# A change to a kernel

A Trainium2 kernel in raw Bass. Each change is traced through the code before it is run; then its result is given, and at the end why.

## The inputs

From the reference program:

~~~python
kernel_name = 'mk_seq_preln_d4_jaxref_r8_61da82'
~~~

The reference program's inputs, by name, type and shape:

~~~text
L0_attn_x: float32 [4, 512, 128]
L0_attn_Wq: float32 [128, 128]
L0_attn_Wk: float32 [128, 128]
L0_attn_Wv: float32 [256, 128]
L0_attn_Wg: float32 [256, 128]
L0_attn_Wgk1: float32 [32, 128]
L0_attn_Wgk2: float32 [128, 32]
L0_attn_bgk2: float32 [128]
L0_attn_Wout: float32 [128, 256]
L0_attn_rms_w: float32 [64]
L0_ffn_w_gate: float32 [16, 128]
L0_ffn_w1_e: float32 [16, 64, 128]
L0_ffn_w3_e: float32 [16, 64, 128]
L0_ffn_w2_e: float32 [16, 128, 64]
L0_ffn_w1_s: float32 [128, 128]
L0_ffn_w3_s: float32 [128, 128]
L0_ffn_w2_s: float32 [128, 128]
L1_attn_q_a: float32 [16, 128, 64]
L1_attn_q_b: float32 [16, 64, 8]
L1_attn_k_a: float32 [16, 128, 64]
L1_attn_k_b: float32 [16, 64, 8]
L1_attn_v_w: float32 [128, 128]
L1_attn_v_b: float32 [128]
L1_attn_o_w: float32 [128, 128]
L1_attn_o_b: float32 [128]
L1_ffn_up: float32 [8, 256, 128]
L1_ffn_gate: float32 [8, 256, 128]
L1_ffn_down: float32 [8, 128, 256]
L1_ffn_router: float32 [8, 128]
L1_ffn_w_up_s: float32 [256, 128]
L1_ffn_w_gate_s: float32 [256, 128]
L1_ffn_w_down_s: float32 [128, 256]
L2_attn_ln1_g: float32 [128]
L2_attn_ln1_b: float32 [128]
L2_attn_ln2_g: float32 [128]
L2_attn_ln2_b: float32 [128]
L2_attn_ca_sub_w: float32 [2, 384, 128]
L2_attn_ca_Wl_w: float32 [1, 2]
L2_attn_ca_W_w: float32 [384, 128]
L2_attn_ca_B_w: float32 [384, 128]
L2_attn_ca_sub_b: float32 [2, 384]
L2_attn_ca_Wl_b: float32 [1, 2]
L2_attn_ca_W_b: float32 [384]
L2_attn_ca_B_b: float32 [384]
L2_attn_cp_sub_w: float32 [2, 128, 128]
L2_attn_cp_Wl_w: float32 [1, 2]
L2_attn_cp_W_w: float32 [128, 128]
L2_attn_cp_B_w: float32 [128, 128]
L2_attn_cp_sub_b: float32 [2, 128]
L2_attn_cp_Wl_b: float32 [1, 2]
L2_attn_cp_W_b: float32 [128]
L2_attn_cp_B_b: float32 [128]
L2_attn_cf_sub_w: float32 [2, 512, 128]
L2_attn_cf_Wl_w: float32 [1, 2]
L2_attn_cf_W_w: float32 [512, 128]
L2_attn_cf_B_w: float32 [512, 128]
L2_attn_cf_sub_b: float32 [2, 512]
L2_attn_cf_Wl_b: float32 [1, 2]
L2_attn_cf_W_b: float32 [512]
L2_attn_cf_B_b: float32 [512]
L2_attn_cm_sub_w: float32 [2, 128, 512]
L2_attn_cm_Wl_w: float32 [1, 2]
L2_attn_cm_W_w: float32 [128, 512]
L2_attn_cm_B_w: float32 [128, 512]
L2_attn_cm_sub_b: float32 [2, 128]
L2_attn_cm_Wl_b: float32 [1, 2]
L2_attn_cm_W_b: float32 [128]
L2_attn_cm_B_b: float32 [128]
L2_ffn_w1_w: float32 [512, 128]
L2_ffn_w1_s: float32 [512]
L2_ffn_w2_w: float32 [512, 128]
L2_ffn_w2_s: float32 [512]
L2_ffn_h1_w: float32 [512, 512]
L2_ffn_h1_s: float32 [512]
L2_ffn_h2_w: float32 [512, 512]
L2_ffn_h2_s: float32 [512]
L2_ffn_w3_w: float32 [128, 512]
L2_ffn_w3_s: float32 [128]
L3_attn_Wq: float32 [1024, 128]
L3_attn_bq: float32 [1024]
L3_attn_Wk: float32 [1024, 128]
L3_attn_bk: float32 [1024]
L3_attn_Wv: float32 [1024, 128]
L3_attn_bv: float32 [1024]
L3_attn_Wo: float32 [128, 1024]
L3_attn_bo: float32 [128]
L3_ffn_wg: float32 [128, 8]
L3_ffn_w1: float32 [8, 128, 512]
L3_ffn_b1: float32 [8, 512]
L3_ffn_w2: float32 [8, 512, 128]
L3_ffn_b2: float32 [8, 128]
~~~

## The kernel

This version passes the check below. Parts that the changes do not touch are left out, as marked.

~~~python
from contextlib import ExitStack
import concourse.bass as bass
from concourse import mybir
import numpy as np
STAGES = (0, 1, 2, 3, 4, 5, 6, 7)
ALU = mybir.AluOpType
ACT = mybir.ActivationFunctionType
AX = mybir.AxisListType
F32 = mybir.dt.float32
F32R = mybir.dt.float32r
BF16 = mybir.dt.bfloat16
U32 = mybir.dt.uint32
P = 128
B, S, D = 4, 512, 128
TPC = S // P
NT = B * TPC
# ... lines 17 to 24 left out
class Steps:
    def __init__(self, eng, sem, base, total):
        self.eng, self.sem, self.base, self.total, self.n = eng, sem, base, total, 0
# ... lines 28 to 36 left out
    def end(self):
        assert self.n == self.total, (self.sem, self.n, self.total)
class Shared:
    def __init__(self, nc, ctx, weights, extra):
# ... lines 41 to 43 left out
        self.ident = ctx.enter_context(nc.sbuf_tensor("ident", [P, P], F32))
# ... lines 45 to 66 left out
    def spare(self, ctx, name, stage, n):
# ... lines 68 to 73 left out
        return ctx.enter_context(self.nc.sbuf_tensor(name, [P, n], F32))[:, :]
# ... lines 75 to 91 left out
class LayerNorm:
    def __init__(self, sh, ctx, tag, ps=None, src=None, keep=None, affine=None, split=False):
# ... lines 94 to 98 left out
        self.sh, self.ps, self.keep, self.affine = sh, ps, keep, affine
        self.src = sh.x if src is None else src
        sb = lambda n, shape: ctx.enter_context(nc.sbuf_tensor(f"{tag}_{n}", shape, F32))
        sem = lambda n: sh.sem(f"{tag}_{n}")
        self.stats = sb("ln_stats", [P, NT, 6])
# ... lines 104 to 111 left out
    def vector(self, dve):
        nc = self.sh.nc
        for t in range(NT):
            nc.vector.bn_stats(self.stats[:, t, :], self.src[:, t, :]).then_inc(self.s_stats, 1)
            if t >= 1:
                dve.wait_ge(self.s_stats, t)
                nc.vector.bn_aggr(self.mv[:, t - 1, :], self.stats[:, t - 1, :]).then_inc(self.s_mv, 1)
        dve.wait_ge(self.s_stats, NT)
        nc.vector.bn_aggr(self.mv[:, NT - 1, :], self.stats[:, NT - 1, :]).then_inc(self.s_mv, 1)
# ... lines 121 to 128 left out
    def stats_of(self, dve, c):
        nc = self.sh.nc
        for t in range(c * TPC, (c + 1) * TPC):
            nc.vector.bn_stats(self.stats[:, t, :], self.src[:, t, :]).then_inc(self.s_stats, 1)
        for t in range(c * TPC, (c + 1) * TPC):
            dve.wait_ge(self.s_stats, t + 1)
            nc.vector.bn_aggr(self.mv[:, t, :], self.stats[:, t, :]).then_inc(self.s_mv, 1)
    def scaled(self, dve, c):
# ... lines 137 to 152 left out
    def rstd_of(self, pool, c):
        nc = self.sh.nc
        ts = slice(c * TPC, (c + 1) * TPC)
        pool.wait_ge(self.s_mv, (c + 1) * TPC)
        nc.gpsimd.tensor_scalar(self.rstd[:, ts], self.mv[:, ts, 1], LN_EPS, 1.0,
                                ALU.add, ALU.mult).then_inc(self.s_eps, 1)
        pool.wait_ge(self.s_eps, c + 1)
        nc.gpsimd.tensor_tensor(self.rstd[:, ts], self.rstd[:, ts], self.sh.mhalf[:, ts],
                                ALU.pow).then_inc(self.s_rstd, 1)
    def turned(self, pe, c, ps=None):
# ... lines 163 to 171 left out
    def copied(self, act, c, ps=None):
        nc = self.sh.nc
        act.wait_ge(self.s_T, c + 1)
        dst, ps = self.sh.xnT[:, c * S:(c + 1) * S], self.ps[c % 2][:, :] if ps is None else ps
        if self.split:
            nc.scalar.copy(self.hi[:, c * S:(c + 1) * S], ps).then_inc(self.s_hi, 1)
# ... lines 178 to 193 left out
class SplitWeights:
# ... lines 195 to 200 left out
    def scalar(self, which=None):
        for n in which or range(len(self.pieces)):
            self.nc.scalar.copy(self.parts[n][0][:, :], self.pieces[n]).then_inc(self.s_hi, 1)
# ... lines 204 to 208 left out
def ranks(nc, st, rank, s, before, gt, eq, parts=(0, 1, 2)):
# ... lines 210 to 232 left out
def gated_linear_attention(sh, stage, heads=4, dk=32, dv=64, rank=32, gate_norm=32.0, rms_eps=1e-5):
    nc, w, tag = sh.nc, sh.w(stage), f"s{stage}"
    E, W = heads * dv, P // TPC
# ... lines 236 to 239 left out
    with ExitStack() as ctx:
        sb = lambda m, shape, dt=F32: ctx.enter_context(nc.sbuf_tensor(f"{tag}_{m}", shape, dt))
        sem = lambda m: sh.sem(f"{tag}_{m}")
        bank = lambda m, n=1: ctx.enter_context(nc.psum_tensor(f"{tag}_{m}", [P, n, S], F32))
        odd = [bank(f"odd_jobs{i}")[:, 0, :] for i in range(2)]
        ps_a, ps_o = bank("pair_products", heads), bank("o", 2)
        ln = LayerNorm(sh, ctx, tag, [ps_o[:, 0, :], ps_o[:, 1, :]])
# ... lines 247 to 253 left out
        pairs = sb("pairs", [P, TPC, heads, P])
# ... lines 255 to 262 left out
        later, below = sb("later", [P, W]), sb("below", [P, W])
# ... lines 264 to 267 left out
        s_const, s_mask = sem("constants_made"), sem("mask_steps")
# ... lines 269 to 328 left out
        def _(pool):
            nc.gpsimd.iota(it[:, :], pattern=[[1, W]], base=0, channel_multiplier=0).then_inc(s_const, 1)
            nc.gpsimd.iota(ij[:, :], pattern=[[0, W]], base=0, channel_multiplier=1).then_inc(s_const, 1)
            ln.rstd_of(pool, 0)
            nc.gpsimd.memset(qx[:, 0, :, :], 0.0).then_inc(s_cleared, 1)
            nc.gpsimd.memset(tri[:, :], 1.0 / gate_norm).then_inc(s_const, 1)
            nc.gpsimd.memset(state[:, :], 0.0).then_inc(s_const, 1)
            pool.wait_ge(s_const, 4)
            nc.gpsimd.affine_select(out=tri[:, :], in_=tri[:, :], compare_op=ALU.is_ge, fill=0.0, base=0,
                                    pattern=[[1, P]], channel_multiplier=-1).then_inc(s_const, 1)
# ... lines 339 to 343 left out
            nc.gpsimd.memset(pairs[:, :, :, :], 0.0).then_inc(s_const, 1)
# ... lines 345 to 380 left out
        def _(pe):
# ... lines 382 to 458 left out
            def states(c):
                half = lambda i: ps_o[:, i // 2, (i % 2) * E:(i % 2 + 1) * E]
# ... lines 461 to 508 left out
            pe.wait_ge(s_const, 6)
# ... lines 510 to 537 left out
        def _(act):
            act.wait_ge(sh.wsem[stage], 16)
            def project(c):
# ... lines 541 to 543 left out
                nc.scalar.copy(gk[:, :], odd_bank("gk", c)[0:rank, :]).then_inc(s_gk, 1)
# ... lines 545 to 550 left out
                for h in range(heads):
                    rows = slice(h * dk, (h + 1) * dk)
                    nc.scalar.activation(qx[rows, c % 2, h, :], odd_bank("q", c)[rows, :], ACT.Copy,
                                         scale=dk ** -0.5).then_inc(s_qx, 1)
                nc.scalar.activation(qT[:, c % 2, :], odd_bank("q", c), ACT.Copy, scale=dk ** -0.5).then_inc(s_qk, 1)
                act.wait_ge(s_proj, c * 3 + 3)
                nc.scalar.copy(kT[:, c % 2, :], odd_bank("k", c)).then_inc(s_qk, 1)
            def softplus(c):
                act.wait_ge(s_abs, c + 1)
                nc.scalar.activation(soft[:, :], soft[:, :], ACT.Exp, scale=-1.0).then_inc(s_e, 1)
                act.wait_ge(s_e, c + 1)
                nc.scalar.activation(soft[:, :], soft[:, :], ACT.Ln, bias=1.0).then_inc(s_soft, 1)
            def sums(c):
# ... lines 564 to 567 left out
                nc.scalar.copy(b[:, c % 2, :], odd_bank("b", c)).then_inc(s_bs, 1)
# ... lines 569 to 585 left out
            def rects(c):
# ... lines 587 to 591 left out
                nc.scalar.copy(by_bank[0:64, :, :, 64:P], cut(0, 64, place[64])).then_inc(s_rect, 1)
                for k in (0, 64):
                    nc.scalar.copy(by_bank[k:k + 32, :, :, k + 32:k + 64], cut(k, 32, place[32])).then_inc(s_rect, 1)
            def to_end(c):
# ... lines 596 to 598 left out
                nc.scalar.copy(kdec[:, :, :].rearrange("p i d -> p (i d)"), odd_bank("kd", c)).then_inc(s_kd, 1)
            def windows(c):
                act.wait_ge(s_step, (c + 1) * LOW)
                for k in range(TPC):
                    rows = slice(k * W, (k + 1) * W)
                    nc.scalar.copy(pairs[rows, :, :, rows], near[rows, c % 2, :, :, :]).then_inc(s_win, 1)
# ... lines 605 to 610 left out
            def turned_o(c):
# ... lines 612 to 614 left out
                for k in range(2):
                    nc.scalar.copy(ogT[:, k, :], ps_o[:, k, :]).then_inc(s_ogTs, 1)
# ... lines 617 to 656 left out
        def _(dve):
            def make_masks():
                mk = Steps(dve, s_mask, 0, 7 + 3 * len(low))
                dve.wait_ge(s_const, 2)
# ... lines 661 to 674 left out
            def gate_input(c):
                dve.wait_ge(s_zp, c + 1)
                nc.vector.tensor_tensor(by_chunk(z[:, :]), by_chunk(odd_bank("z", c)),
                                        w["bgk2"].unsqueeze(1).broadcast_to([P, TPC, P]), ADD).then_inc(s_z, 1)
# ... lines 679 to 687 left out
            def scaled(c, levels):
# ... lines 689 to 754 left out
            def update(c, i):
# ... lines 756 to 760 left out
                if n == 0:
                    dve.wait_ge(s_const, 4)
# ... lines 763 to 772 left out
            def mean_square(c):
# ... lines 774 to 776 left out
                nc.vector.tensor_reduce(ss[:, :], by_head(sq[:, :, :]), AX.X, ADD).then_inc(s_sum, 1)
                dve.wait_ge(s_sum, c + 1)
                nc.vector.tensor_scalar(ss[:, :], ss[:, :], 1.0 / dv, rms_eps, MUL, ADD).then_inc(s_ss, 1)
            def gated(c):
# ... lines 781 to 783 left out
                nc.vector.tensor_tensor(by_head(og[:, :, :]),
                                        ps_o[:, :, :].rearrange("p k (i h e) -> p (k i h) e", h=heads, e=dv),
                                        rrms[:, :].unsqueeze(2).broadcast_to([P, TPC * heads, dv]), MUL).then_inc(s_on, 1)
# ... lines 787 to 844 left out
def route_groups(nc, st, part, s, comb, before, gt, eq, small, groups=4, top_groups=2, top=4):
# ... lines 846 to 854 left out
    masked, rank, total = region(0, e), region(1, e), region(2, 1)
# ... lines 856 to 882 left out
def routed_ffn(sh, stage, n_exp, f_exp, f_shared, score_func, route, part_steps):
# ... lines 884 to 888 left out
    total = B * units
    K, LAG, DEEP = 3 * n_exp, 3, 4
    with ExitStack() as ctx:
        sb = lambda n, shape, dt=F32: ctx.enter_context(nc.sbuf_tensor(f"{tag}_{n}", shape, dt))
        sem = lambda n: sh.sem(f"{tag}_{n}")
        bank = lambda n, shape=(P, S), dt=F32: ctx.enter_context(nc.psum_tensor(f"{tag}_{n}", list(shape), dt))
# ... lines 895 to 900 left out
        ln = LayerNorm(sh, ctx, tag, [ps_comb[0], ps_yT], split=True)
# ... lines 902 to 917 left out
        pick = sb("pick", [P, n_exp], BF16)
        sel = sb("sel", [P, units - n_shared, P], BF16)
        before = sb("before", [P, n_exp, n_exp], BF16)
# ... lines 921 to 940 left out
        def _(pool):
            nc.gpsimd.memset(pick[:, :], 0.0).then_inc(s_pick, 1)
# ... lines 943 to 963 left out
        def _(pe):
            pe.wait_ge(sh.wsem[stage], 16)
            def logits(first, n):
                pe.wait_ge(ln.ready, first + n)
# ... lines 968 to 1046 left out
        def _(act):
# ... lines 1048 to 1058 left out
            def high(n):
# ... lines 1060 to 1062 left out
                nc.scalar.copy(hid_hi[:, n % DEEP, :], hidden[:, n % DEEP, :]).then_inc(s_hi, 1)
            def take_y(c):
# ... lines 1065 to 1067 left out
                nc.scalar.copy(yT[:, :], ps_yT[:, :]).then_inc(s_yT, 1)
            for n in range(total):
                c, u = divmod(n, units)
                if u == n_shared:
                    act.wait_ge(s_partsT, c + 1)
                    nc.scalar.copy(combT[:, :], ps_combT).then_inc(s_combT, 1)
# ... lines 1074 to 1085 left out
        def _(dve):
# ... lines 1087 to 1105 left out
            nc.vector.tensor_copy(sel[:, :, :].rearrange("p u f -> p (u f)").rearrange("p (e f) -> p e f", e=n_exp),
                                  pick[:, :].unsqueeze(2).broadcast_to([P, n_exp, f_exp])).then_inc(s_sel, 1)
# ... lines 1108 to 1140 left out
def ternary_ffn(sh, stage, hid=512):
    nc, w, tag = sh.nc, sh.w(stage), f"s{stage}"
    n = hid // P
    with ExitStack() as ctx:
        sb = lambda m, shape, dt=F32: ctx.enter_context(nc.sbuf_tensor(f"{tag}_{m}", shape, dt))
        sem = lambda m: sh.sem(f"{tag}_{m}")
        bank = lambda m, shape=(P, S): ctx.enter_context(nc.psum_tensor(f"{tag}_{m}", list(shape), F32))
# ... lines 1148 to 1151 left out
        ln = LayerNorm(sh, ctx, tag, ps_t, split=True)
# ... lines 1153 to 1236 left out
        def _(act):
# ... lines 1238 to 1241 left out
            for c in range(B):
                for f in range(n):
                    act.wait_ge(s_up, c * n + f + 1)
                    nc.scalar.activation(silu[:, f % 2, :], ps_a[f % 2][:, :], ACT.Silu,
                                         scale=w["w1_s"][:, f:f + 1]).then_inc(s_silu, 1)
# ... lines 1247 to 1250 left out
                for s_sum, first, ps, out, scale, s_out in ((s_p1, 1, ps_a, h1, w["h1_s"], s_h1),
                                                            (s_p2, 0, ps_b, h2, w["h2_s"], s_h2)):
                    for f in range(n):
                        act.wait_ge(s_sum, first + c * n + f + 1)
                        if s_out is s_h2 and f == 0:
                            act.wait_ge(s_y, 1 + c)
                        nc.scalar.activation(out[:, f, :], ps[f % 2][:, :], ACT.Gelu,
                                             scale=scale[:, f:f + 1]).then_inc(s_out, 1)
# ... lines 1259 to 1294 left out
QUADS = H8 // 4
# ... lines 1296 to 1323 left out
def causal_plan():
    plan, total = [], B * QUADS
# ... lines 1326 to 1337 left out
def causal_attention(sh, stage, ctx, ln, probs, p1, p2, po, pm, wst, qk_bias, s_wst, wv, wo, v_bias, o_bias, scale,
# ... lines 1339 to 1341 left out
    sb = lambda m, shape, dt=F32: ctx.enter_context(nc.sbuf_tensor(f"{tag}_{m}", shape, dt))
# ... lines 1343 to 1360 left out
    s_max, s_neg, s_maxT, s_sub = sem("scores_for_max"), sem("max_done"), sem("max_transposed"), sem("max_in_stack")
# ... lines 1362 to 1367 left out
    plan = causal_plan()
    odd = [item for item in plan if item[0] in ("q", "k", "maxT", "v", "oT", "y")]
    block = ctx.enter_context(nc.Block())
    def emptied(item):
# ... lines 1372 to 1374 left out
        return {"maxT": s_sub, "v": s_v32, "oT": s_oTs, "y": s_x}[what], n + 1
# ... lines 1376 to 1381 left out
    def _(pool):
# ... lines 1383 to 1396 left out
        for c in range(B):
            ts = slice(c * TPC, (c + 1) * TPC)
            nc.gpsimd.tensor_tensor(resid[:, ts, :], resid[:, ts, :],
                                    o_bias.unsqueeze(1).broadcast_to([P, TPC, D]), ALU.add).then_inc(s_bias, 1)
# ... lines 1401 to 1420 left out
    def _(pe):
# ... lines 1422 to 1429 left out
        def project(item):
            what, q = item
            c, g = divmod(q, QUADS)
# ... lines 1433 to 1442 left out
        def scores_for_max(q, u):
# ... lines 1444 to 1446 left out
            if m >= 2:
                pe.wait_ge(s_neg, m - 1)
# ... lines 1449 to 1453 left out
        def max_transposes(item):
            q = item[1]
            odd_bank(item)
            pe.wait_ge(s_neg, UNITS * (q + 1))
            for i in range(TPC):
                last = nc.tensor.transpose(pm[:, i * P:(i + 1) * P],
                                           wide[:, q % 2, i, :, :].rearrange("p x r -> p (x r)"), sh.ident[:, :])
            last.then_inc(s_maxT, 1)
# ... lines 1462 to 1472 left out
        def pv(q, j):
            c, g = divmod(q, QUADS)
# ... lines 1475 to 1487 left out
        def turn(q):
            pe.wait_ge(s_oq, q + 1)
            for i in range(TPC):
                last = nc.tensor.transpose(po[:, i * P:(i + 1) * P], oq[:, i * P:(i + 1) * P], sh.ident[:, :])
            last.then_inc(s_turn, 1)
        def turn_out(item):
            odd_bank(item)
            pe.wait_ge(s_norm, QUADS * (item[1] + 1))
            for i in range(TPC):
                last = nc.tensor.transpose(pm[:, i * P:(i + 1) * P], o[:, i, :], sh.ident[:, :])
# ... lines 1498 to 1503 left out
        for item in plan:
# ... lines 1505 to 1511 left out
            elif item[0] == "maxT":
# ... lines 1513 to 1515 left out
            elif item[0] == "pv":
                pv(*item[1:])
# ... lines 1518 to 1524 left out
    def _(act):
        before_scalar(act)
        act.wait_ge(s_setup, SETUP)
        for item in plan:
            if item[0] in ("q", "k"):
# ... lines 1530 to 1534 left out
                nc.scalar.activation(low[:, k, :], pm[:, :], ACT.Identity, bias=low_bias[:, k, g:g + 1],
                                     scale=sel[:, k:k + 1]).then_inc(s_low, 1)
            elif item[0] == "exp_done":
# ... lines 1538 to 1542 left out
                if r < 4:
                    nc.scalar.activation(probs[:, q % 2, r, :], p2[n % 2][:, :], ACT.Exp, scale=scale).then_inc(s_exp, 1)
                else:
                    half = slice((r - 4) * S, (r - 3) * S)
                    nc.scalar.activation(probs[:, q % 2, 4, half].rearrange("p (b n) -> p b n", b=2),
                                         p2[n % 2][:, :].rearrange("p (b n) -> p b n", b=2)[:, :, 0:2 * P],
                                         ACT.Exp, scale=scale).then_inc(s_exp, 1)
            elif item[0] == "pv_done":
                act.wait_ge(s_pv, item[1] + 1)
                nc.scalar.copy(oq[:, :], po[:, :]).then_inc(s_oq, 1)
            elif item[0] == "oT_done":
                act.wait_ge(s_oT, item[1] + 1)
                nc.scalar.copy(oT, pm[:, :]).then_inc(s_oTs, 1)
    @block.vector
    def _(dve):
# ... lines 1558 to 1566 left out
        if qk_bias is None:
            st.did(nc.vector.memset(bias[:, 0, :], 0.0))
            st.then(nc.vector.tensor_copy(bias[:, 1, :], one[:, :].broadcast_to([P, QUADS])))
        else:
            st.did(nc.vector.tensor_copy(bias[:, 0, :], qk_bias[:, 0:QUADS]))
            st.then(nc.vector.tensor_tensor(bias[:, 1, :], qk_bias[:, QUADS:2 * QUADS],
                                            one[:, :].broadcast_to([P, QUADS]), ALU.add))
# ... lines 1574 to 1580 left out
        for item in plan:
# ... lines 1582 to 1588 left out
            elif item[0] == "v_done":
# ... lines 1590 to 1593 left out
                nc.vector.tensor_tensor(v32[:, c % 2, :, :, 0:HD8],
                                        pm[:, :].rearrange("p (i h d) -> p i h d", i=TPC, h=H8),
                                        v_bias.rearrange("p (h d) -> p h d", h=H8).unsqueeze(1).broadcast_to(
                                            [P, TPC, H8, HD8]), ALU.add).then_inc(s_v32, 1)
            elif item[0] == "max":
# ... lines 1599 to 1601 left out
                if u == 0 and q >= 2:
                    dve.wait_ge(s_maxT, q - 1)
                for x, i, at in max_units(u):
                    n = (i + 1) * P
                    last = nc.vector.tensor_tensor_reduce(out=junk[:, m % 2, at:at + n], in0=p1[m % 2][:, at:at + n],
                                                          in1=mask[:, S - n:S], scale=1.0, scalar=-3.0e38,
                                                          op0=ALU.add, op1=ALU.max,
                                                          accum_out=wide[:, q % 2, i, x, 24:25])
                last.then_inc(s_neg, 1)
            elif item[0] == "less":
                q = item[1]
                dve.wait_ge(s_maxT, q + 1)
                rows = stacks[0][:, q % SLOTS, :]
                nc.vector.tensor_tensor(rows, rows.bitcast(F32), pm[:, :], ALU.subtract).then_inc(s_sub, 1)
            elif item[0] == "norm":
                q = item[1]
                c, g = divmod(q, QUADS)
# ... lines 1619 to 1624 left out
                nc.vector.tensor_tensor(
                    o[:, :, 32 * g:32 * g + 32].rearrange("p t (x d) -> p t x d", x=4), quad[:, :, :, 0:HD8],
                    recip[:, :, :].unsqueeze(3).broadcast_to([P, TPC, 4, HD8]), ALU.mult).then_inc(s_norm, 1)
# ... lines 1628 to 1634 left out
def low_rank_attention(sh, stage):
    nc, w, tag = sh.nc, sh.w(stage), f"s{stage}"
    R = 64
    with ExitStack() as ctx:
        bank = lambda m, shape=(P, S): ctx.enter_context(nc.psum_tensor(f"{tag}_{m}", list(shape), F32))
        p1 = [bank(f"for_max{i}") for i in range(2)]
        p2 = [bank(f"scores{i}", (P, 1024)) for i in range(2)]
        po, pm = bank("pv"), bank("odd_jobs")
        wst = ctx.enter_context(nc.sbuf_tensor(f"{tag}_w_stacked", [P, 2, H8, 4, HD8], F32))
        s_zero, s_prod, s_weff = (sh.sem(f"{tag}_{m}") for m in ("w_cleared", "factors_multiplied", "weff_ready"))
        ln = LayerNorm(sh, ctx, tag, p1)
# ... lines 1646 to 1655 left out
        def factors_scalar(act):
            act.wait_ge(s_zero, 1)
            for k in range(2):
                act.wait_ge(s_prod, k + 1)
                nc.scalar.copy(wst[:, k, :, 0:3, :], p2[k][:, 0:D].rearrange("p (h d) -> p h d", h=H8).unsqueeze(
                    2).broadcast_to([P, H8, 3, HD8])).then_inc(s_weff, 1)
# ... lines 1662 to 1676 left out
def generated_attention(sh, stage):
    nc, w, tag = sh.nc, sh.w(stage), f"s{stage}"
    width = sum(n for _, n in L2_SEGMENTS)
    with ExitStack() as ctx:
        bank = lambda m, shape=(P, S): ctx.enter_context(nc.psum_tensor(f"{tag}_{m}", list(shape), F32))
# ... lines 1682 to 1684 left out
        po, pm = bank("pv"), bank("odd_jobs")
# ... lines 1686 to 1690 left out
        ln = LayerNorm(sh, ctx, tag, p1, src=sh.hs, affine=(w["ln1_g"], w["ln1_b"]))
# ... lines 1692 to 1706 left out
        def tanh_scalar(act):
# ... lines 1708 to 1710 left out
            for k, (name, m) in enumerate(L2_SEGMENTS):
                for i, sub in enumerate((w["sub0"], sub1)):
                    nc.scalar.activation(sub[:, at:at + m], sub[:, at:at + m], ACT.Identity,
                                         scale=w["a"][:, 2 * k + i:2 * k + i + 1]).then_inc(s_mix, 1)
# ... lines 1715 to 1720 left out
            for k in range(2):
                nc.scalar.copy(wst[:, k, :, 0:3, :], gen["ca_w"][:, k * D:(k + 1) * D].rearrange(
                    "p (h d) -> p h d", h=H8).unsqueeze(2).broadcast_to([P, H8, 3, HD8])).then_inc(s_wst, 1)
# ... lines 1724 to 1740 left out
def generated_mlp(sh, stage, hid=512):
# ... lines 1742 to 1744 left out
    with ExitStack() as ctx:
        sb = lambda m, shape, dt=F32: ctx.enter_context(nc.sbuf_tensor(f"{tag}_{m}", shape, dt))
        sem = lambda m: sh.sem(f"{tag}_{m}")
        bank = lambda m, shape=(P, S): ctx.enter_context(nc.psum_tensor(f"{tag}_{m}", list(shape), F32))
# ... lines 1749 to 1751 left out
        ln = LayerNorm(sh, ctx, tag, ps_t, src=sh.hs, affine=(w["ln2_g"], w["ln2_b"]))
# ... lines 1753 to 1757 left out
        def _(pool):
            for c in range(B):
                ln.rstd_of(pool, c)
            for c in range(B):
                pool.wait_ge(ln.s_xn, (c + 1) * TPC)
                ts = slice(c * TPC, (c + 1) * TPC)
                nc.gpsimd.tensor_tensor(sh.x[:, ts, :], sh.x[:, ts, :],
                                        gen["cm_b"].unsqueeze(1).broadcast_to([P, TPC, D]), ALU.add).then_inc(s_bias, 1)
# ... lines 1766 to 1799 left out
        def _(dve):
            dve.sem_inc(s_x, 1)
            ln.stats_of(dve, 0)
            for c in range(B):
                if c + 1 < B:
                    ln.stats_of(dve, c + 1)
                ln.scaled(dve, c)
            for c in range(B):
                dve.wait_ge(s_bias, c + 1)
                dve.wait_ge(s_y, 1 + c + 1)
                nc.vector.tensor_tensor(sh.x[:, tiles(c), :], sh.x[:, tiles(c), :], ps_y[0][:, :, :],
                                        ALU.add).then_inc(s_x, 1)
def generated_block(sh, stage):
    nc = sh.nc
    with ExitStack() as ctx:
        sh.hs = ctx.enter_context(nc.sbuf_tensor("hs", [P, NT, D], F32))
# ... lines 1816 to 1843 stand in the diff
    PAIRS, NV = heads // 2, 2 * TPC
    SLOTS = 3
    WEIGHTS = ("wq", "wk", "wv")
    with ExitStack() as ctx:
        sb = lambda m, shape, dt=F32: ctx.enter_context(nc.sbuf_tensor(f"{tag}_{m}", shape, dt))
        sem = lambda m: sh.sem(f"{tag}_{m}")
        bank = lambda m, n=1: ctx.enter_context(nc.psum_tensor(f"{tag}_{m}", [P, n, S], F32))
        pj = [bank(f"odd_jobs{i}")[:, 0, :] for i in range(2)]
        p1, p2 = bank("for_max", 2), bank("scores", 2)
        both = bank("pv_and_sums", 2)
        po, ps_sum = both[:, 0, :], both[:, 1, :]
        ln = LayerNorm(sh, ctx, tag)
        w_hi, w_lo = ({m: sb(f"{m}_{part}", [P, heads * dh], F32R) for m in WEIGHTS} for part in ("hi", "lo"))
        x_hi, x_lo = (sb(f"xnT_{m}", [P, 2, S], F32R) for m in ("hi", "lo"))
# ... lines 1858 to 1864 stand in the diff
        added = [w[m].rearrange("p (x n) -> p x n", x=2) for m in ("wq", "wk")]
        acc = sh.xnT[:, :].rearrange("p (g x n) -> p g x n", g=2, x=2)
        recip = sb("recip", [P, S])
        bo = sb("bo", [P, D])
        oT = sh.spare(ctx, f"{tag}_oT", stage, PAIRS * S).rearrange("p (k n) -> p k n", n=S)
        s_const = sem("constants_made")
        s_whi, s_wlo = sem("w_hi_ready"), sem("w_lo_ready")
# ... lines 1872 to 1874 left out
        s_max, s_neg, s_maxT = sem("scores_for_max"), sem("max_done"), sem("max_transposed")
        s_mrow = sem("max_rows_ready")
# ... lines 1877 to 1881 left out
        plan = full_plan(PAIRS)
        odd = [item for item in plan if item[0] in ("ln", "proj", "maxT", "v", "out")]
        fills = {item: k for k, item in enumerate(odd)}
        chunks = [(m, half) for half in range(2) for m in WEIGHTS]
        split_at = {chunk: k + 1 for k, chunk in enumerate(chunks)}
        block = ctx.enter_context(nc.Block())
        def emptied(item):
# ... lines 1889 to 1891 left out
            if what == "proj":
                return s_lo, 2 * item[1] + item[2] + 1
            if what == "maxT":
                return s_mrow, item[1] + 1
# ... lines 1896 to 1898 left out
        def max_bank(g, j):
            return both if g == 0 and j % 2 else p1
# ... lines 1901 to 1908 left out
        def _(pool):
            def add_bias(c):
# ... lines 1911 to 1913 left out
                nc.gpsimd.tensor_tensor(sh.x[:, ts, :], sh.x[:, ts, :],
                                        bo[:, :].unsqueeze(1).broadcast_to([P, TPC, D]), ALU.add).then_inc(s_bias, 1)
            def low_weights(k):
                m, half = chunks[k]
                at = slice(half * S, (half + 1) * S)
                pool.wait_ge(s_whi, k + 1)
                nc.gpsimd.tensor_tensor(w_lo[m][:, at], w[m][:, at], w_hi[m][:, at].bitcast(F32),
                                        ALU.subtract).then_inc(s_wlo, 1)
            pool.wait_ge(sh.wsem[stage], 16)
            nc.gpsimd.memset(negmax[:, :, :, :], 0.0).then_inc(s_const, 1)
            ln.rstd_of(pool, 0)
# ... lines 1925 to 1940 stand in the diff
                    nc.gpsimd.tensor_tensor(added[half], probs[:, g % 2, 2 * half, :, :],
                                            probs[:, g % 2, 2 * half + 1, :, :], ALU.add).then_inc(s_added, 1)
                pool.wait_ge(s_added, 2 * g + 2)
                if g >= 2:
# ... lines 1945 to 1953 stand in the diff
        def _(pe):
            pe.wait_ge(sh.wsem[stage], 16)
            for k in range(PAIRS):
                last = nc.tensor.matmul(po[:, 0:D], w["bv"][:, k:k + 1].broadcast_to([P, P]),
                                        w["wo"][:, k * D:(k + 1) * D], start=(k == 0), stop=(k == PAIRS - 1))
            last.then_inc(s_bvo, 1)
            def odd_bank(item):
                k = fills[item]
                if k >= 2:
                    pe.wait_ge(*emptied(odd[k - 2]))
                return pj[k % 2]
            for item in plan:
# ... lines 1966 to 1968 left out
                elif what == "proj":
                    _, g, k = item
                    c, n = divmod(g, PAIRS)
# ... lines 1972 to 1977 left out
                elif what == "v":
                    _, c, u = item
                    i, half = divmod(u, 2)
                    ps = odd_bank(item)
                    pe.wait_ge(s_wlo, split_at["wv", half])
                    pe.wait_ge(s_xlo, c + 1)
                    rows, at = slice(i * P, (i + 1) * P), slice(half * S, (half + 1) * S)
                    split_product(ps, (x_hi[:, c % 2, rows], x_lo[:, c % 2, rows]),
                                  (w_hi["wv"][:, at], w_lo["wv"][:, at])).then_inc(s_v, 1)
                elif what == "max":
# ... lines 1988 to 1990 left out
                    if g or j > 1:
                        pe.wait_ge(s_neg, TPC * g + j - (g == 0))
                    if (g, j) == (0, 1):
                        pe.wait_ge(s_bo, 1)
                    for x in range(2):
                        rows = slice(x * dh, (x + 1) * dh)
                        last = nc.tensor.matmul(max_bank(g, j)[:, x, :], hi[0][rows, g % SLOTS, j * P:(j + 1) * P],
                                                hi[1][rows, g % SLOTS, :], start=True, stop=True)
                    last.then_inc(s_max, 1)
                elif what == "maxT":
# ... lines 2001 to 2010 stand in the diff
                    if j == 0:
                        pe.wait_ge(s_lo, 2 * g + 2)
                        pe.wait_ge(s_mrow, g + 1)
                        pe.wait_ge(s_const, 5)
                    if g or j:
                        pe.wait_ge(s_exp, TPC * g + j)
                    for part in range(4):
                        for x in range(2):
                            rows = slice(x * dh, (x + 1) * dh)
                            kp, qp = ((hi[1][rows, slot, at], hi[0][rows, slot, :]),
                                      (lo[1][rows, slot, at], hi[0][rows, slot, :]),
                                      (hi[1][rows, slot, at], lo[0][rows, slot, :]),
                                      (pick[rows, :], mrow[rows, g % 2, :]))[part]
                            last = nc.tensor.matmul(p2[:, x, :], kp, qp, start=(part == 0), stop=(part == 3))
                    last.then_inc(s_sc, 1)
                elif what == "pv":
                    _, g, j = item
                    c, n = divmod(g, PAIRS)
# ... lines 2029 to 2033 left out
                    if j == 0 and not g:
                        pe.wait_ge(s_neg, TPC)
                    for x in range(2):
                        last = nc.tensor.matmul(po[x * dh:(x + 1) * dh, :],
                                                v[:, c % 2, j, (2 * n + x) * dh:(2 * n + x + 1) * dh],
# ... lines 2039 to 2041 left out
                elif what == "sum":
# ... lines 2043 to 2046 left out
                    if not g:
                        pe.wait_ge(s_neg, TPC)
                    for x in range(2):
                        last = nc.tensor.matmul(ps_sum[x * dh:(x + 1) * dh, :], ones[:, :], acc[:, g % 2, x, :],
                                                start=True, stop=True)
                    last.then_inc(s_sum, 1)
                elif what == "out":
                    _, c, i = item
                    ps = odd_bank(item)
                    pe.wait_ge(s_norm, PAIRS * (c + 1))
                    for n in range(PAIRS):
                        last = nc.tensor.matmul(ps[:, 0:D], oT[:, n, i * P:(i + 1) * P], w["wo"][:, n * D:(n + 1) * D],
                                                start=(n == 0), stop=(n == PAIRS - 1))
                    last.then_inc(s_y, 1)
        @block.scalar
        def _(act):
            act.wait_ge(sh.wsem[stage], 16)
            for m, half in chunks:
                at = slice(half * S, (half + 1) * S)
                nc.scalar.copy(w_hi[m][:, at], w[m][:, at]).then_inc(s_whi, 1)
            for item in plan:
                what = item[0]
                if what == "ln":
                    c = item[1]
                    act.wait_ge(ln.s_T, c + 1)
                    nc.scalar.copy(x_hi[:, c % 2, :], pj[fills[item] % 2]).then_inc(s_xhi, 1)
                elif what == "proj":
                    _, g, k = item
                    n = g % PAIRS
                    act.wait_ge(s_proj, 2 * g + k + 1)
                    nc.scalar.activation(hi[k][:, g % SLOTS, :], pj[fills[item] % 2], ACT.Identity,
                                         bias=w["b" + "qk"[k]][:, n:n + 1]).then_inc(s_hi, 1)
# ... lines 2079 to 2085 stand in the diff
                    act.wait_ge(s_v, NV * c + u + 1)
                    if c >= 2 and u == 0:
                        act.wait_ge(s_pv, PAIRS * (c - 1))
                    nc.scalar.copy(v[:, c % 2, i, half * S:(half + 1) * S], pj[fills[item] % 2]).then_inc(s_vs, 1)
                elif what == "sc":
                    _, g, j = item
                    act.wait_ge(s_sc, TPC * g + j + 1)
# ... lines 2093 to 2095 left out
                    nc.scalar.activation(probs[:, g % 2, j, :, :], p2[:, :, :], ACT.Exp, scale=dh ** -0.5).then_inc(s_exp, 1)
        @block.vector
        def _(dve):
            for item in plan:
                what = item[0]
                if what == "stats":
                    ln.stats_of(dve, item[1])
                elif what == "ln":
                    c = item[1]
                    dve.wait_ge(s_xhi, c + 1)
# ... lines 2106 to 2112 stand in the diff
                        nc.vector.tensor_tensor(bo[:, :], po[:, 0:D], w["bo"], ALU.add).then_inc(s_bo, 1)
                elif what == "proj":
                    _, g, k = item
                    n = g % PAIRS
                    dve.wait_ge(s_hi, 2 * g + k + 1)
                    nc.vector.scalar_tensor_tensor(out=lo[k][:, g % SLOTS, :], in0=pj[fills[item] % 2],
                                                   scalar=w["b" + "qk"[k]][:, n:n + 1],
                                                   in1=hi[k][:, g % SLOTS, :].bitcast(F32),
                                                   op0=ALU.add, op1=ALU.subtract).then_inc(s_lo, 1)
                elif what == "max":
                    _, g, j = item
# ... lines 2124 to 2132 stand in the diff
                    dve.wait_ge(s_sum, g + 1)
                    if g:
                        dve.wait_ge(s_norm, g)
                    nc.vector.reciprocal(recip[:, at], ps_sum[:, at]).then_inc(s_rec, 1)
                elif what == "norm":
                    g = item[1]
                    c, n = divmod(g, PAIRS)
# ... lines 2140 to 2144 left out
                elif what == "out":
# ... lines 2146 to 2149 left out
                    nc.vector.tensor_tensor(sh.x[:, t, :], sh.x[:, t, :], pj[fills[item] % 2][:, 0:D],
                                            ALU.add).then_inc(s_x, 1)
def dispatched_ffn(sh, stage, n_exp=8, hid=512, top=2):
# ... lines 2153 to 2155 left out
    U = top * NT
# ... lines 2157 to 2159 left out
    with ExitStack() as ctx:
        sb = lambda m, shape, dt=F32: ctx.enter_context(nc.sbuf_tensor(f"{tag}_{m}", shape, dt))
        sem = lambda m: sh.sem(f"{tag}_{m}")
        bank = lambda m: ctx.enter_context(nc.psum_tensor(f"{tag}_{m}", [P, S], F32))
# ... lines 2164 to 2171 left out
        ln = LayerNorm(sh, ctx, tag, ps_t, keep=xn[:, :, 0:D])
# ... lines 2173 to 2182 left out
        before = sb("before", [P, n_exp, n_exp])
# ... lines 2184 to 2194 left out
        total = sb("gate_sum", [P, NT])
        upto = sb("counts_up_to", [P, 2, NT + U, n_exp])
        loc = sb("loc", [P, U])
        first = sb("first_slot", [P, U])
# ... lines 2199 to 2209 left out
        s_const, s_zero, s_zeroed = sem("constants_made"), sem("zeros_made"), sem("slots_cleared")
# ... lines 2211 to 2222 left out
        def _(sp):
# ... lines 2224 to 2239 left out
            for half in s_out:
                sp.wait_ge(half, 16 * n_slot * n_exp // 2)
# ... lines 2242 to 2246 left out
        def _(pool):
            nc.gpsimd.memset(ones[:, :], 1.0).then_inc(s_const, 1)
            nc.gpsimd.memset(tri[:, :], 1.0).then_inc(s_const, 1)
            nc.gpsimd.memset(upto[:, :, :, :], 0.0).then_inc(s_const, 1)
            nc.gpsimd.iota(spare_i[:, :], pattern=[[P, U]], base=slots, channel_multiplier=1).then_inc(s_const, 1)
            pool.wait_ge(s_const, 4)
            nc.gpsimd.affine_select(out=tri[:, :], in_=tri[:, :], compare_op=ALU.is_gt, fill=0.0, base=0,
                                    pattern=[[1, P]], channel_multiplier=-1).then_inc(s_const, 1)
# ... lines 2255 to 2275 left out
        def _(pe):
# ... lines 2277 to 2284 left out
            pe.wait_ge(s_const, 5)
# ... lines 2286 to 2289 left out
            def turn(e):
# ... lines 2291 to 2293 left out
                for i in range(n_slot):
                    last = nc.tensor.transpose(ps_t[e % 2][:, i * P:(i + 1) * P], rows[:, e % 3, i, 0:D], sh.ident[:, :])
# ... lines 2296 to 2326 left out
        def _(act):
# ... lines 2328 to 2331 left out
            for e in range(n_exp):
# ... lines 2333 to 2335 left out
                nc.scalar.copy(rowsT[:, e % 2, :], ps_t[e % 2][:, :]).then_inc(s_rowsT, 1)
# ... lines 2337 to 2344 left out
        def _(dve):
# ... lines 2346 to 2354 left out
            wide = lambda a: a.unsqueeze(2).broadcast_to([P, a.shape[1], n_exp])
            per_e = lambda a: a.unsqueeze(1).broadcast_to([P, U, n_exp])
            twice = lambda a: a.unsqueeze(1).broadcast_to([P, top] + a.shape[1:])
            by_choice = lambda a: a.rearrange("p (k t) e -> p k t e", k=top)
            dve.wait_ge(s_logits, 1)
            st.then(nc.vector.tensor_reduce(stat[:, :], logits, AX.X, ALU.max))
            nc.vector.tensor_tensor(probs[:, :, :], logits, wide(stat[:, :]), ALU.subtract).then_inc(s_less, 1)
            dve.wait_ge(s_exp, 1)
            st.then(nc.vector.tensor_reduce(stat[:, :], probs[:, :, :], AX.X, ALU.add))
# ... lines 2364 to 2378 left out
            st.then(nc.vector.tensor_reduce(gate[:, :], picked[:, :, :], AX.X, ALU.add))
            st.then(nc.vector.tensor_tensor(total[:, :], gate[:, 0:NT], gate[:, NT:], ALU.add))
            st.then(nc.vector.reciprocal(total[:, :], total[:, :]))
            for k in range(top):
                st.did(nc.vector.tensor_tensor(gate[:, k * NT:(k + 1) * NT], gate[:, k * NT:(k + 1) * NT], total[:, :],
                                               ALU.mult))
            dve.wait_ge(s_count, 1)
            dve.wait_ge(s_const, 3)
# ... lines 2387 to 2396 left out
            st.then(nc.vector.tensor_reduce(loc[:, :], picked[:, :, :], AX.X, ALU.add))
            st.then(nc.vector.tensor_tensor(picked[:, :, :], chosen[:, :, :], per_e(base[:, :]), ALU.mult))
            st.then(nc.vector.tensor_reduce(first[:, :], picked[:, :, :], AX.X, ALU.add))
            st.did(nc.vector.tensor_scalar(valid[:, :], loc[:, :], cap - 0.5, None, ALU.is_lt))
            st.did(nc.vector.tensor_copy(spare[:, :], spare_i[:, :]))
            st.then(nc.vector.scalar_tensor_tensor(out=where[:, :], in0=loc[:, :], scalar=cap - 1.0, in1=first[:, :],
# ... lines 2403 to 2411 left out
            n_first = upto[:, k, NT + NT - 1, :].unsqueeze(2).broadcast_to([P, n_exp, n_slot])
            at.then(nc.vector.tensor_tensor(second[:, :, :], slot[:, :].unsqueeze(1).broadcast_to([P, n_exp, n_slot]),
# ... lines 2414 to 2416 left out
            for e in range(n_exp):
# ... lines 2418 to 2423 left out
                nc.vector.tensor_tensor(y[:, e % 2, :, :], ps_y[e % 2][:, :].rearrange("p (t d) -> p t d", t=n_slot),
                                        b2[:, e * D:(e + 1) * D].unsqueeze(1).broadcast_to([P, n_slot, D]),
# ... lines 2426 to 2435 left out
def program(nc, x_in, weights, extra, out):
    with ExitStack() as ctx:
        sh = Shared(nc, ctx, weights, extra)
# ... lines 2439 to 2441 left out
        with nc.Block() as block:
# ... lines 2443 to 2450 left out
            def _(pool):
                nc.gpsimd.memset(sh.mhalf[:, :], -0.5).then_inc(s_half, 1)
                for n, m in enumerate((sh.ident, sh.identb)):
# ... lines 2454 to 2491 left out
def _rows(v):
    import numpy as np
    return np.broadcast_to(v.reshape(1, -1), (P, v.size))
# ... lines 2495 to 2544 left out
def kernel(**inputs):
# ... lines 2546 to 2552 left out
    for stage in STAGES:
# ... lines 2554 to 2560 left out
        packed = np.zeros((P, sum(v.shape[1] for _, v in parts)), np.float32)
# ... lines 2562 to 2571 left out
~~~

## The check

Each version is built for the chip and then run in the instruction-level simulator with its race detector on. The run must end, and the outputs must be finite and agree with the reference within bounds. A version can fail by a data race, a semaphore race, a deadlock, NaN or inf, wrong values, a read of memory that it has not written, or a refusal by the build. The simulator fills memory that was never written with NaN and refuses most reads of bytes that still belong to an earlier tile.

## Change 1, to the kernel above

~~~diff
--- before.py
+++ after.py
@@ -1816,28 +1816,28 @@
         generated_attention(sh, stage)
         generated_mlp(sh, stage)
 def full_plan(pairs):
+    total = B * pairs
+    v_of = {2: (0, 1), 3: (2, 3), 4: (4,), 5: (5,), 6: (6,), 7: (7,)}
     plan = [("stats", 0), ("scaled", 0), ("ln", 0), ("proj", 0, 0), ("proj", 0, 1), ("max", 0, 0), ("max", 0, 1)]
-    plan += [("proj", 1, 0), ("max", 0, 2), ("proj", 1, 1), ("max", 0, 3), ("v", 0, 0), ("v", 0, 1), ("maxT", 0)]
-    plan += [("v", 0, 2), ("v", 0, 3)]
-    total = B * pairs
+    plan += [("proj", 1, 0), ("max", 0, 2), ("proj", 1, 1), ("max", 0, 3), ("v", 0, 0), ("maxT", 0), ("max", 1, 0)]
+    plan += [("v", 0, 1), ("max", 1, 1)]
     for g in range(total + 1):
         c, n = divmod(g, pairs)
         now, nxt, nxt2, prev = g < total, g + 1 < total, g + 2 < total, g > 0
-        v = [("v", c + 1, 2 * (n - 2) + i) for i in range(2)] if now and c + 1 < B and 2 <= n < 6 else []
-        first = [("v", 0, u) for u in range(4, 2 * TPC)] if g == 0 else []
-        stats = [("stats", c + 1)] if now and c + 1 < B and n == 0 else []
-        scaled = [("scaled", c + 1)] if now and c + 1 < B and n == 1 else []
-        ln = [("ln", c + 1)] if now and c + 1 < B and n == 1 else []
+        more = now and c + 1 < B
+        v = [("v", c + 1, u) for u in v_of.get(n, ())] if more else []
+        first = [("v", 0, u) for u in range(2, 2 * TPC)] if g == 0 else []
         o = [("out", c - 1, i) for i in range(TPC)] if now and c and n == 1 else []
         r = [("recip", g - 1, j) for j in range(TPC)] if prev else []
-        plan += [("sc", g, 0)] * now + stats + [("max", g + 1, 0)] * nxt + [("pv", g - 1, 0)] * prev + first[0:2]
-        plan += v[0:1] + o[0:2] + [("max", g + 1, 1)] * nxt
-        plan += [("sc", g, 1)] * now + first[2:4] + [("pv", g - 1, 1)] * prev + [("max", g + 1, 2)] * nxt + scaled
-        plan += v[1:2] + o[2:4] + [("sum", g - 1)] * prev + r[0:2]
-        plan += [("sc", g, 2)] * now + [("max", g + 1, 3)] * nxt + [("pv", g - 1, 2)] * prev
-        plan += [("proj", g + 2, 0)] * nxt2 + r[2:4]
-        plan += [("sc", g, 3)] * now + [("maxT", g + 1)] * nxt + [("proj", g + 2, 1)] * nxt2 + ln
-        plan += [("pv", g - 1, 3)] * prev + [("norm", g - 1)] * prev
+        later = [[("max", g + 1 + (j + 2) // TPC, (j + 2) % TPC)] * (nxt if j < 2 else nxt2) for j in range(TPC)]
+        plan += [("sc", g, 0)] * now + later[0] + v[:-1] + [("proj", g + 2, k) for k in range(2)] * nxt2 + first[0:1]
+        plan += [("stats", c + 1)] * (more and n == 0) + [("scaled", c + 1)] * (more and n == 1)
+        plan += [("sc", g, 1)] * now + later[1] + first[1:3] + [("pv", g - 1, 0), ("pv", g - 1, 1), ("sum", g - 1)] * prev
+        plan += o[0:2] + r[0:1]
+        plan += [("sc", g, 2)] * now + later[2] + r[1:2] + first[3:4] + [("maxT", g + 1)] * nxt + v[-1:]
+        plan += [("ln", c + 1)] * (more and n == 1) + r[2:3]
+        plan += [("sc", g, 3)] * now + later[3] + r[3:4] + first[4:6] + [("pv", g - 1, 2), ("pv", g - 1, 3)] * prev
+        plan += [("norm", g - 1)] * prev + o[2:4]
     return plan + [("out", B - 1, i) for i in range(TPC)]
 def full_attention(sh, stage, heads=16, dh=64):
     nc, w, tag = sh.nc, sh.w(stage), f"s{stage}"
@@ -1858,7 +1858,8 @@
         hi = [sb(f"{m}_hi", [P, SLOTS, S], F32R) for m in "qk"]
         lo = [sb(f"{m}_lo", [P, SLOTS, S], F32R) for m in "qk"]
         v = sb("v", [P, 2, TPC, heads * dh])
-        negmax = sb("negmax", [P, TPC, 2, dh])
+        negmax = sb("negmax", [P, 2, 2, dh])
+        one_of, any_of = sb("row_is_of_block", [P, TPC]), sb("row_is_of_a_block", [P, 1])
         mrow, pick = sb("max_rows", [P, 2, S], F32R), sb("pick_max_rows", [P, P], F32R)
         ones = sb("ones", [P, dh])
         probs = sb("probs", [P, 2, TPC, 2, S])
@@ -1925,16 +1926,14 @@
             low_weights(0)
             low_weights(1)
             nc.gpsimd.memset(ones[:, :], 1.0).then_inc(s_const, 1)
-            nc.gpsimd.memset(pick[:, :].bitcast(F32), 0.0).then_inc(s_const, 1)
-            pool.wait_ge(s_const, 3)
-            for x in range(2):
-                nc.gpsimd.memset(pick[x * dh:x * dh + 1, :].bitcast(F32), 1.0).then_inc(s_const, 1)
-                pool.wait_ge(s_const, 4 + x)
             for k in range(2, len(chunks)):
                 low_weights(k)
             pool.wait_ge(s_wlo, len(chunks))
             for g in range(B * PAIRS):
+                c, n = divmod(g, PAIRS)
                 for half in range(2):
+                    if half == 1 and n == 0 and c + 1 < B:
+                        ln.rstd_of(pool, c + 1)
                     pool.wait_ge(s_exp, TPC * g + 2 * half + 2)
                     if half == 0 and g:
                         pool.wait_ge(s_acc, g)
@@ -1945,9 +1944,6 @@
                     pool.wait_ge(s_sum, g - 1)
                 nc.gpsimd.tensor_tensor(acc[:, g % 2, :, :], added[0], added[1],
                                         ALU.add).then_inc(s_acc, 1)
-                c, n = divmod(g, PAIRS)
-                if n == 0 and c + 1 < B:
-                    ln.rstd_of(pool, c + 1)
                 if n == PAIRS // 2:
                     add_bias(c)
         @block.tensor
@@ -2001,10 +1997,8 @@
                     g = item[1]
                     ps = odd_bank(item)
                     pe.wait_ge(s_neg, TPC * (g + 1))
-                    for j in range(TPC):
-                        last = nc.tensor.transpose(ps[:, j * P:(j + 1) * P],
-                                                   negmax[:, j, :, :].rearrange("p x r -> p (x r)"), sh.ident[:, :])
-                    last.then_inc(s_maxT, 1)
+                    nc.tensor.transpose(ps[:, 0:P], negmax[:, g % 2, :, :].rearrange("p x r -> p (x r)"),
+                                        sh.ident[:, :]).then_inc(s_maxT, 1)
                 elif what == "sc":
                     _, g, j = item
                     at, slot = slice(j * P, (j + 1) * P), g % SLOTS
@@ -2079,7 +2073,12 @@
                 elif what == "maxT":
                     g = item[1]
                     act.wait_ge(s_maxT, g + 1)
-                    nc.scalar.copy(mrow[:, g % 2, :], pj[fills[item] % 2]).then_inc(s_mrow, 1)
+                    if g == 0:
+                        act.wait_ge(s_const, 4)
+                    for j in range(TPC):
+                        last = nc.scalar.activation(mrow[:, g % 2, j * P:(j + 1) * P], pj[fills[item] % 2][:, 0:P],
+                                                    ACT.Identity, scale=one_of[:, j:j + 1])
+                    last.then_inc(s_mrow, 1)
                 elif what == "v":
                     _, c, u = item
                     i, half = divmod(u, 2)
@@ -2106,7 +2105,15 @@
                     nc.vector.tensor_tensor(x_lo[:, c % 2, :], pj[fills[item] % 2], x_hi[:, c % 2, :].bitcast(F32),
                                             ALU.subtract).then_inc(s_xlo, 1)
                 elif what == "scaled":
+                    if item[1] == 0:
+                        nc.vector.tensor_tensor(one_of[:, :], sh.ident[:, 0:TPC], sh.ident[:, dh:dh + TPC],
+                                                ALU.add).then_inc(s_const, 1)
                     ln.scaled(dve, item[1])
+                    if item[1] == 0:
+                        dve.wait_ge(s_const, 3)
+                        nc.vector.tensor_reduce(any_of[:, :], one_of[:, :], AX.X, ALU.add).then_inc(s_const, 1)
+                        dve.wait_ge(s_const, 4)
+                        nc.vector.tensor_copy(pick[:, :], any_of[:, :].broadcast_to([P, P])).then_inc(s_const, 1)
                     if item[1] == 0:
                         dve.wait_ge(sh.wsem[stage], 16)
                         dve.wait_ge(s_bvo, 1)
@@ -2124,9 +2131,9 @@
                     dve.wait_ge(s_max, TPC * g + j + 1)
                     if (g, j) == (0, 0):
                         dve.wait_ge(s_const, 1)
-                    if j == 0 and g:
-                        dve.wait_ge(s_maxT, g)
-                    nc.vector.tensor_reduce(negmax[:, j, :, 0], max_bank(g, j)[:, :, :], AX.X, ALU.max, negate=True).then_inc(s_neg, 1)
+                    if j == 0 and g >= 2:
+                        dve.wait_ge(s_maxT, g - 1)
+                    nc.vector.tensor_reduce(negmax[:, g % 2, :, j], max_bank(g, j)[:, :, :], AX.X, ALU.max, negate=True).then_inc(s_neg, 1)
                 elif what == "recip":
                     _, g, j = item
                     at = slice(j * P, (j + 1) * P)
~~~

### Trace

1. Hunks in order.
 - `full_plan`: items reordered. `max` now runs two blocks further ahead, `v` is spread over n = 2..7, `proj(g+2)` moves to the first slot, and `o[2:4]` moves behind `norm`.
 - Buffers: `negmax` goes from [P, 4, 2, 64] to [P, 2, 2, 64]; `one_of` [P, 4] and `any_of` [P, 1] are new.
 - Pool: the memsets and waits that built `pick` are removed; `ln.rstd_of(pool, c + 1)` moves between the two adds.
 - PE: four transposes per `maxT` become one, into `ps[:, 0:P]`.
 - ACT: one copy into `mrow` becomes four scaled activations.
 - DVE: makes `one_of`, `any_of` and `pick`, raising `s_const`; the `max` reduce writes `negmax[:, g % 2, :, j]` and waits on `s_maxT` for g - 1.

2. Values. `one_of = ident[:, 0:4] + ident[:, 64:68]`, so partitions j and 64 + j have 1 in column j. `any_of` is 1 on partitions 0..3 and 64..67, 0 elsewhere. The transpose puts `negmax[:, slot, x, j]` on partition 64x + j. ACT writes `mrow[r, j*P:(j+1)*P] = ps[r, 0:P] * one_of[r, j]`, so partition 64x + j is non-zero only in query block j. The fourth matmul part sums `pick` times `mrow` over 64 partitions of one half; in block j only row 64x + j contributes. That is the negated max of head x. The other columns of `negmax` stay at the memset's 0.0, so no NaN is multiplied by 0.

3. `s_const`. Pool gives two increments (`negmax`, `ones`), DVE gives `one_of`, `any_of`, `pick`. Can a wait be met by the wrong increments? `dve.wait_ge(s_const, 3)` needs both Pool increments and the first DVE one, since DVE's second follows that wait. Value 4 implies `any_of` done, 5 implies `pick` done. ACT waits 4 before reading `one_of`; PE waits 5 before `pick`. DVE's wait for 1 at `max` (0, 0) could on its own be met by `one_of`, but DVE has passed 4 by then, in `scaled` 0. Closed by that order on the queue.

4. Could DVE's wait for 3 hang? Pool raises the second increment after `ln.rstd_of(pool, 0)` and `low_weights(0)`, `(1)`. The first needs stats 0, before `scaled` on DVE; the others need `s_whi` of 1 and 2 from ACT's opening loop, which waits only on weights. No path back to DVE's wait.

5. Operand legality. `one_of` comes from two slices of `ident` at the same start partition; the Trainium skill's vector page warns only of inputs starting in different quadrants. `pick` is F32R written by DVE, as `lo` is. The scale `one_of[:, j:j+1]` is a [P, 1] pointer scalar, and the input is PSUM, which ScalarE may read. SBUF falls by about 1 KiB. Only the last of four activations raises `s_mrow`; the skill gives ScalarE's queue as strict FIFO, so the last finishes behind its neighbours.

6. `negmax` slots. `max(2, 0)` writes slot 0 and waits `s_maxT` 1, the transpose of g = 0. `max(3, 0)` waits 2, given by `maxT(1)` in iteration 0. In iteration 10, `max(12, 0)` waits 11, given by `maxT(10)` in iteration 9. The last, `max(31, 0)` in iteration 29, waits 30, from `maxT(29)` in iteration 28. Each is issued earlier, and slots are disjoint.

7. Order of `max`. The prologue gives (0, 0..3), (1, 0), (1, 1). Iteration g gives (g+1, 2), (g+1, 3), (g+2, 0), (g+2, 1); at g = 30 only (31, 2), (31, 3); at g = 31 none. So `s_neg` counts stay in order. PE's `TPC * g + j` before `max(g, j)` keeps `p1` single-buffered: `max(1, 0)` waits 4, `max(1, 1)` waits 5. `maxT(g+1)` follows `max(g+1, 3)` and `max(g+2, 0)`; it waits 4(g+2), which DVE reaches without it.

8. `hi`/`lo` slots. `proj(g+2)` reuses slot (g-1) % 3. PE issues it after `sc(g, 0)`, beyond `sc(g-1, 3)`, and ACT's `hi` write follows its `s_sc` wait for `sc(g-1, 3)` on its queue. `lo` follows through `s_hi`. `mrow[(g+1) % 2]` was read by `sc(g-1, *)`, which ACT has also waited out. Closed.

9. Odd banks. Prologue: ln 0, proj (0,0), (0,1), (1,0), (1,1), v (0,0), maxT 0, v (0,1). v (0,0) waits `s_lo` 3, maxT waits `s_lo` 4, v (0,1) waits `s_vs` of 1. Iteration 0 continues with proj (2,0) on `s_mrow` 1. `first` is u = 2..7 cut [0:1], [1:3], [3:4], [4:6], complete before `pv(0, 0)` in iteration 1. `v_of` covers u = 0..7 in order by n = 7. PE, ACT and DVE run one list, so the odd-bank waits point backwards.

10. Pool's moved `rstd_of`. At g = 0 it waits `s_mv` 8, given by `stats(1)` in iteration 0, behind `max(1, 2)` and `proj(2, *)`, none of which needs Pool's second add of g = 0. `scaled(1)` in iteration 1 precedes DVE's `recip(0, 0)`, whose wait on `s_sum` is its first that depends on acc(0). No cycle.

11. PSUM of `both`. `pv` writes bank 0 while `recip` reads bank 1, separate banks. For group 0, `pv` and `sum` still wait `s_neg` 4, after the max reads.

12. `o[2:4]` now stands behind `norm(g-1)` at n = 1. In iteration 9, `norm(8)` has n = 0 and writes `oT` piece 0 for c = 1, while `out(0, 2)` and `out(0, 3)` still read piece 0 of c = 0. In the old order DVE's own `out(0, 3)` came first. Is there now a race? It depends on whether `norm` waits for `s_y`; those lines (2140 to 2144) are left out. With such a wait, is there a cycle? `out(0, 2)` needs its bank emptied by `maxT(10)` on ACT, `out(0, 3)` by `ln(2)`, whose `x_lo` DVE writes before `norm`; `s_norm` 8 came in iteration 8. At g = 25 `out(2, 2)` needs `out(2, 1)` added, also ahead of `norm`. So such a wait would be satisfiable; printed lines show no fault, yet the place stays open.

13. Forecast. The masks, counters, slots and odd-bank chain close. The riskiest new access whose guard is printed is the early write to `negmax[:, g % 2]`, closed by `dve.wait_ge(s_maxT, g - 1)`. The remaining doubt is the `oT` rewrite of step 12, a possible data race if no hidden wait guards it. The version is expected to pass.

Verdict before the run: it passes the check (chance of passing: 73 in 100).

### Result

The version passed the check. It also gave the right result on a Trainium2 chip.

## Why change 1 passed

A near version deadlocked:

~~~text
DeadlockException: Deadlock detected!
simulate(): machine quiescent with 19 timeline(s) still parked — deadlock:
  core 0 I-13491: parked on SemWait { wait: SyncWait { sync_type: semaphore, id: 200, ant_name: Some("s6_probs_ready"), wait_mode: sem_ge_imm, wait_value: Some(10), wait_reg: None }, receive_overhead_ns: 8 }
  core 0 I-14051: parked on SemWait { wait: SyncWait { sync_type: semaphore, id: 206, ant_name: Some("s6_v_in_sbuf"), wait_mode: sem_ge_imm, wait_value: Some(10), wait_reg: None }, receive_overhead_ns: 12 }
[cut]
~~~

From that version to this one:

~~~diff
--- before.py
+++ after.py
@@ -1831,9 +1831,9 @@
         r = [("recip", g - 1, j) for j in range(TPC)] if prev else []
         later = [[("max", g + 1 + (j + 2) // TPC, (j + 2) % TPC)] * (nxt if j < 2 else nxt2) for j in range(TPC)]
-        plan += [("sc", g, 0)] * now + later[0] + v[1:] + [("proj", g + 2, k) for k in range(2)] * nxt2 + first[0:1]
+        plan += [("sc", g, 0)] * now + later[0] + v[:-1] + [("proj", g + 2, k) for k in range(2)] * nxt2 + first[0:1]
         plan += [("stats", c + 1)] * (more and n == 0) + [("scaled", c + 1)] * (more and n == 1)
         plan += [("sc", g, 1)] * now + later[1] + first[1:3] + [("pv", g - 1, 0), ("pv", g - 1, 1), ("sum", g - 1)] * prev
         plan += o[0:2] + r[0:1]
-        plan += [("sc", g, 2)] * now + later[2] + r[1:2] + first[3:4] + [("maxT", g + 1)] * nxt + v[0:1]
+        plan += [("sc", g, 2)] * now + later[2] + r[1:2] + first[3:4] + [("maxT", g + 1)] * nxt + v[-1:]
         plan += [("ln", c + 1)] * (more and n == 1) + r[2:3]
         plan += [("sc", g, 3)] * now + later[3] + r[3:4] + first[4:6] + [("pv", g - 1, 2), ("pv", g - 1, 3)] * prev
~~~

The easiest place to break is the order in which `v` pieces enter the plan. PE raises `s_v` once per piece, in issue order, while ACT waits on a value taken from the piece's index: `act.wait_ge(s_v, NV * c + u + 1)`. Pieces must therefore be issued in rising `u`.

At n = 2 and n = 3, `v_of` gives two pieces. The passing lines put `v[:-1]` in the first slot and `v[-1:]` in the third, so at g = 2 `("v", 1, 0)` comes before `("v", 1, 1)`. `s_v` is 8 after batch 0, and ACT waits for 9, then 10.

The near version used `v[1:]` first and `v[0:1]` later, so `("v", 1, 1)` was issued first. It brought `s_v` to 9 while ACT waited for 10. PE reached `("proj", 4, 1)`, whose bank was last filled by that piece, and waited for `s6_v_in_sbuf` 10 (I-14051, likely). The missing `("v", 1, 0)` stood later on PE's queue. ACT never reached the exp of `("sc", 2, 1)`, so the wait on `s6_probs_ready` 10 stayed parked (I-13491, likely Pool's first half of g = 2: 4 * 2 + 2).

With a single piece, at n = 4 to 7, both slicings agree. The rule comes from the code. ACT's own parked wait is cut from the message.

The trace in hindsight. Step 9 came closest to the deciding place, but "`v_of` covers u = 0..7 in order by n = 7" looks at the table and not at the slices `v[:-1]` and `v[-1:]` that place the pieces, and its "waits point backwards" depends on that order. The same words could have been written of the deadlocked version, so the outcome was reached without the real risk.

Step 12 rested on left-out lines around `norm`. The passed run settles that its `oT` rewrite neither raced nor deadlocked in the simulator; the right result on the chip agrees, but the guard itself is not printed. Step 9 also assumed the unprinted return of `emptied` for `v`; the message's `s6_v_in_sbuf` wait of 10 fits that assumption.

To carry over. When a plan's items are split over slots and a consumer waits on a count computed from the item's index, expand the slices for a trip with more than one item and check that the producer issues them in index order.
